# A change to a kernel

A Trainium2 kernel in raw Bass. Each change is traced through the code before it is run; then its result is given, and at the end why.

## The inputs

From the reference program:

~~~python
kernel_name = 'mk_dlrm_tower_d1_rec_r8_2d8ee4'
~~~

The reference program's inputs, by name, type and shape:

~~~text
dense_ctx: float32 [2048, 16]
ids: int32 [2048, 16]
tbl_0: float32 [12500, 16]
tbl_1: float32 [1250, 16]
tbl_2: float32 [1250, 16]
tbl_3: float32 [125000, 16]
tbl_4: float32 [1000, 16]
tbl_5: float32 [1250, 16]
tbl_6: float32 [12500, 16]
tbl_7: float32 [1000, 16]
tbl_8: float32 [12500, 16]
tbl_9: float32 [125000, 16]
tbl_10: float32 [1000, 16]
tbl_11: float32 [12500, 16]
tbl_12: float32 [1250, 16]
tbl_13: float32 [1000, 16]
tbl_14: float32 [125000, 16]
tbl_15: float32 [1000, 16]
r_x0: float32 [2048, 39, 16]
W_top1: float32 [272, 512]
b_top1: float32 [512]
W_top2: float32 [512, 256]
b_top2: float32 [256]
W_top3: float32 [256, 1]
L0_rec_w: float32 [16, 16, 16]
L0_rec_alpha: float32 [624, 16]
L0_rec_hv: float32 [16, 16, 1]
~~~

## The kernel

This version passes the check below.

~~~python
from contextlib import ExitStack
import concourse.bass as bass
from concourse import mybir
B, F, S, D, K = 2048, 39, 16, 16, 16
P = 128
HB = 256
NH = B // HB
CH = 2 * HB
NCH = B // CH
UNITS = 2 * ((F + 7) // 8)
BT = CH // P
NT = B // P
FT = (F + 7) // 8
HP = D // 2
QH = HP // 2
CW = 8
ZW = 2 * K
H1, H2 = 512, 256
VOCAB = [12500, 1250, 1250, 125000, 1000, 1250, 12500, 1000, 12500, 125000, 1000, 12500, 1250, 1000, 125000, 1000]
TP = 125
HOT = [4, 1, 2, 5, 12, 7, 10, 13, 15]
N_FIRST = 4
KT = {f: VOCAB[f] // TP for f in HOT}
KT_AT = {f: sum(KT[g] for g in HOT[:n]) for n, f in enumerate(HOT)}
KT_ALL = sum(KT.values())
PACKS = [HOT[:N_FIRST], HOT[N_FIRST:]]
TABLE_LOADS = [[(0, 112), (112, TP)], [(0, TP)]]
PACK_K = [sum(KT[f] for f in pack) for pack in PACKS]
G = 2
GROUP = {f: KT[f] // G for f in HOT}
KINDS = [[4, 7, 10, 13, 15], [1, 2, 5, 12]]
PLACES = [GROUP[fs[0]] for fs in KINDS]
OF_KIND = slice(HOT.index(KINDS[1][0]), HOT.index(KINDS[1][-1]) + 1)
assert HOT[OF_KIND] == KINDS[1] and all(GROUP[f] == PLACES[kind] for kind in range(2) for f in KINDS[kind])
MASK_ORDER = KINDS[0] + KINDS[1]
MASK_AT = {f: sum(GROUP[g] for g in MASK_ORDER[:n]) for n, f in enumerate(MASK_ORDER)}
N_MASK = sum(GROUP.values())
N_PLACES = max(PLACES)
SIZES = [(0, len(HOT), -G), (0, len(HOT), -1)]
ROUND = float(3 << 22)
def runs(fs):
    found, at = [], 0
    while at < len(fs):
        end = at + 1
        while end < len(fs) and (end == at + 1 or fs[end] - fs[end - 1] == fs[at + 1] - fs[at]):
            end += 1
        found.append((at, end - at, fs[at + 1] - fs[at] if end > at + 1 else 1))
        at = end
    return found
FRONT_FILLS = [[[1, 2], [4]], [[5]], [[7, 10, 13]], [[12], [15]]]
HALF_FILLS = [[[4, 7, 10, 13]], [[15], [1, 2]], [[5, 12]]]
FILLS = [(_n, _runs) for _n in range(8) for _runs in (FRONT_FILLS if _n == 0 else HALF_FILLS)]
FIRST_FILLS = {_n: 0 if _n == 0 else len(FRONT_FILLS) + (_n - 1) * len(HALF_FILLS) for _n in range(9)}
def width(fs):
    return sum(GROUP[f] for f in fs) * D
def spans(fill_runs):
    found = []
    for fs in fill_runs:
        if found and MASK_AT[fs[0]] == MASK_AT[found[-1][-1]] + GROUP[found[-1][-1]]:
            found[-1] = found[-1] + fs
        else:
            found.append(fs)
    return found
assert all(2 * sum(map(width, _runs)) <= 512 for _n, _runs in FILLS)
UH = FT
UNIT_OF = [0, 1, 4, 2, 3]
FILL_OF = [0, 0, 1, 2, 2]
FILL_STEPS = [[0, 1], [2], [3, 4]]
FILL_BLOCKS = [[0, 1], [4], [2, 3]]
X_TILES = 3
STEP_TILE = [0, 0, 1, 2, 2]
LAST_STEP = [1, 2, 4]
TILE_LOADS = [1, 2, 1]
TILE_ROWS = [32, 16, 32]
TILE_AT = [0, 64, 32]
X_ROWS = sum(TILE_ROWS)
NX = 5
NPROD = 4
Y_TILES, QT = 4, 32
GATHERED = [[[f for f in fs if f not in HOT] for fs in ([0, 1, 2, 3, 4, 5, 6], [13, 14, 15], [7, 8, 9, 10, 11, 12])] for n in range(NH)]
FILL_PACK = [max([p for p, pack in enumerate(PACKS[:2]) for f in pack if f < top]) for top in (7, 16, 16)]
def _windows():
    found = []
    for ft in range(FT):
        fs = range(8 * ft, min(8 * ft + 8, F))
        found.append(next((base, inner) for base in range(S * D) for inner in range(4, 9)
                          if all(0 <= 256 * f // F - (base + 13 * (f % 8 // 2) + inner * (f % 2))
                                 and (256 * f + 255) // F - (base + 13 * (f % 8 // 2) + inner * (f % 2)) < CW
                                 for f in fs)))
    return found
WINDOWS = _windows()
def window_start(f):
    base, inner = WINDOWS[f // 8]
    return base + 13 * (f % 8 // 2) + inner * (f % 2)
EC = max(window_start(f) for f in range(8 * FT)) + CW
assert max(window_start(f) for f in range(16)) + CW <= 7 * D and min(window_start(f) for f in range(32, F)) >= 13 * D
AT_IDENT, AT_H_MASK, AT_K_MASK, AT_ROW = 0, P, 3 * P, 3 * P + K
N_CONSTS = AT_ROW + len(SIZES)
STEPS = UH * NH
BEFORE = -1
PLANE_STEPS = {1: [1, 1], 2: [4, 5], 3: [7, 8], **{n: [UH * (n - 1) - 4, UH * (n - 1) - 3] for n in range(4, NH)}}
PICK_STEPS = {1: [2, 2, 3], 2: [6, 7, 7], 3: [9, 10, 11], **{n: [UH * (n - 1) - 2, UH * (n - 1) - 1, UH * (n - 1)] for n in range(4, NH)}}
KEEP_STEPS = {1: [2, 3, 3], 2: [7, 8, 8], 3: [10, 11, 12], **{n: [UH * (n - 1) - 1, UH * (n - 1), UH * (n - 1) + 1] for n in range(4, NH)}}
PLANES, PICKS, KEEPS = {}, {}, {}
for _n in range(1, NH):
    for _g in range(G):
        PLANES.setdefault(PLANE_STEPS[_n][_g], []).append((_n, _g))
    for _i in range(3):
        PICKS.setdefault(PICK_STEPS[_n][_i], []).append(FIRST_FILLS[_n] + _i)
        KEEPS.setdefault(KEEP_STEPS[_n][_i], []).append(FIRST_FILLS[_n] + _i)
def planes_by(n):
    return G * (n + 2)
def kept_at(n, p):
    return 2 * p + 2 if n == 0 else FIRST_FILLS[n + 1]
PE_IDS = 4
JOBS = {BEFORE: [("ids", n, j) for n in range(2) for j in range(0, len(HOT), 2)]}
for _n in range(2, PE_IDS):
    for _j in range(0, len(HOT), 2):
        JOBS.setdefault(2 * _n - 3 + _j // 5, []).append(("ids", _n, _j))
FIRST_JOBS = N_FIRST // 2
IDS_JOBS = (len(HOT) + 1) // 2
for _n in range(NH):
    for _t, _job in [(0, ("l1", _n, 0)), (1, ("l1", _n, 1)), (2, ("l2", _n, 0)), (4, ("l2", _n, 1)), (5, ("l3", _n, 0))]:
        JOBS.setdefault(min(UH * (_n + 1) + _t, STEPS), []).append(_job)
for _s in range(UH, STEPS + 1):
    JOBS.get(_s, []).sort(key=lambda job: job[1])
ALL_JOBS = [job for s in sorted(JOBS) for job in JOBS[s]]
JOB_AT = {job: n for n, job in enumerate(ALL_JOBS)}
def last_ids(n):
    return max(JOB_AT[job] for job in JOB_AT if job[:2] == ("ids", n))
IDLE_TURNS = {(0, 1): 4, (0, 2): 10, (1, 0): 10}
CONTRACTS = {2: [0, 1], 3: [2], 4: [3], 5: [4]}
for _n in range(1, NH):
    CONTRACTS[UH * _n + 3] = [UH * _n, UH * _n + 1, UH * _n + 2]
    CONTRACTS[UH * _n + 5] = [UH * _n + 3, UH * _n + 4]
GATHERS_AFTER = [-1, 1, 2]
def x0_loads(tile):
    return sum(TILE_LOADS[was % X_TILES] for was in range(tile % NX, tile + 1, NX))
CB = 8
CW1, CX = H1 // CB, B // CB
def program(nc, t):
    fp32, bf16, fp16, i32 = mybir.dt.float32, mybir.dt.bfloat16, mybir.dt.float16, mybir.dt.int32
    ALU, ACT = mybir.AluOpType, mybir.ActivationFunctionType
    AX = mybir.AxisListType
    ctx = ExitStack()
    with ctx:
        def sb(name, shape, dt):
            return ctx.enter_context(nc.sbuf_tensor(name, shape, dt))
        def sem(name):
            return ctx.enter_context(nc.semaphore(name))
        banks = [ctx.enter_context(nc.psum_tensor(f"bank{n}", [P, 512], fp32)) for n in range(8)]
        win_bank, o_bank, z_bank, t_bank = banks[0:3], banks[3:5], banks[5], banks[6:8]
        consts = sb("consts", [P, N_CONSTS], fp32)
        ident = consts[:, AT_IDENT:AT_IDENT + P]
        h8_mask = consts[:, AT_H_MASK:AT_H_MASK + 2]
        h4_mask = sb("h4_mask", [P, 2], fp32)
        k_mask = consts[:, AT_K_MASK:AT_K_MASK + K]
        alpha = sb("alpha", [P, FT, K], fp32)
        row_of = sb("row_of", [P, len(SIZES)], fp32)
        id8 = sb("id8", [len(HOT), len(HOT)], fp32)
        of_kind = sb("of_kind", [len(HOT), 1], fp32)
        inverse = sb("inverse", [len(HOT), 1], fp32)
        places = sb("places", [P, N_PLACES], fp32)
        ids_q = sb("ids_q", [len(HOT), B], fp32)
        id_q = sb("id_q", [P, NT, len(HOT)], fp32)
        id_r = sb("id_r", [P, NT, len(HOT)], fp32)
        mask = sb("mask", [P, NT, N_MASK], fp32)
        masked = sb("masked", [P, 2, 512], fp32)
        alpha_r = sb("alpha_r", [P, 2, FT, K], fp32)
        alpha_p = sb("alpha_p", [P, FT, 3, 3 * K], bf16)
        w_hv = sb("w_hv", [P, 2, D + 1], fp32)
        v_dk = sb("v_dk", [P, 2, D], fp32)
        v_diag = sb("v_diag", [P, 2, 2 * P], fp32)
        m_w = sb("m_w", [P, UH, 2 * P], fp32)
        table = sb("table", [TP, KT_ALL, D], fp32)
        parts = sb("parts", [TP, 3, KT_ALL, D], bf16)
        ids_all = sb("ids_all", [P, NT, S], i32)
        ids_half = sb("ids_half", [len(HOT), B], fp16)
        pick = sb("pick", [len(HOT), len(HOT)], fp16)
        ids_b = sb("ids_b", [P, 2, len(HOT), HB], fp16)
        onehot = sb("onehot", [TP, 2, G, len(HOT), HB], bf16)
        e = sb("e", [P, NT, EC], fp32)
        e_cols = sb("e_cols", [P, 2, 2, UH * P], fp32)
        x0 = sb("x0", [P, NX, HP * HB], fp32)
        warm = sb("warm", [P, 2], fp32)
        prod = sb("prod", [P, NPROD, HP * HB], fp32)
        spare = prod[:].rearrange("p a c -> p (a c)")
        n_win = FT * D // 2 * P // 2
        at_win = 2 * HP * HB
        windows_c = spare[:, at_win:at_win + n_win].bitcast(bf16).rearrange("p (g d c) -> p g d c", g=FT, d=D // 2)
        assert at_win + n_win <= NPROD * HP * HB
        rests = [[prod[0:TP, 1, n * PACK_K[0] * D:(n + 1) * PACK_K[0] * D].rearrange("p (k d) -> p k d", d=D) for n in range(2)],
                 [spare[0:TP, at_win + n_win + n * PACK_K[1] * D:at_win + n_win + (n + 1) * PACK_K[1] * D].rearrange("p (k d) -> p k d", d=D) for n in range(2)]]
        assert at_win + n_win + 2 * PACK_K[1] * D <= NPROD * HP * HB
        zeros = sb("zeros", [P, 512], bf16)
        tower = sb("tower", [P, 10 * HB], fp32)
        h1 = tower[:, 0:4 * HB].rearrange("p (a c) -> p a c", a=H1 // P)
        h2 = tower[:, 4 * HB:6 * HB].rearrange("p (a c) -> p a c", a=H2 // P)
        z_t = tower[:, 6 * HB:10 * HB].rearrange("p (n a c) -> p n a c", n=2, a=2)
        ids_hot = tower[0:len(HOT), 0:B].bitcast(i32)
        ab_t = tower[:, 0:2 * FT * P].rearrange("p (s m) -> p s m", s=2)
        ctx_x = sb("ctx_x", [32 + D, B], fp32)
        ctx_w = sb("ctx_w", [32 + D, H1], fp32)
        w1_z = sb("w1_z", [P, 2, H1], fp32)
        w2 = sb("w2", [P, H1 // P, H2], fp32)
        b_w3 = sb("b_w3", [P, (H1 + 2 * H2) // P], fp32)
        b1, b2, w3 = b_w3[:, 0:H1 // P], b_w3[:, H1 // P:(H1 + H2) // P], b_w3[:, (H1 + H2) // P:]
        w3_col = sb("w3_col", [P, H2 // P, QT], fp32)
        y_rows = sb("y_rows", [P, 2, HB // Y_TILES], fp32)
        in_ids = sem("in_ids")
        in_ids_0 = sem("in_ids_0")
        in_ids_hot = sem("in_ids_hot")
        in_row = sem("in_row")
        in_id8 = sem("in_id8")
        ids_stored = sem("ids_stored")
        in_ids_b = {n: sem(f"in_ids_b_{n}") for n in range(PE_IDS, NH)}
        kind_set = sem("kind_set")
        places_set = sem("places_set")
        ids_scaled = sem("ids_scaled")
        place_made = sem("place_made")
        mask_made = sem("mask_made")
        w3_cleared = sem("w3_cleared")
        w3_set = sem("w3_set")
        pick_made = sem("pick_made")
        in_h4 = sem("in_h4")
        in_consts = sem("in_consts")
        in_w_hv = sem("in_w_hv")
        in_alpha = sem("in_alpha")
        in_win = [sem(f"in_win_{n}") for n in range(2)]
        in_table = [sem(f"in_table_{p}") for p in range(2)]
        in_tower = sem("in_tower")
        in_b_w3 = sem("in_b_w3")
        in_ctx = sem("in_ctx")
        in_x0 = [sem(f"in_x0_{slot}") for slot in range(NX)]
        gathered = [[sem(f"gathered_{n}_{j}") for j in range(3)] for n in range(NH)]
        y_stored = [sem(f"y_stored_{n}") for n in range(2)]
        warm_set = sem("warm_set")
        ids_cast = sem("ids_cast")
        padded = sem("padded")
        v_made = sem("v_made")
        v_spread = sem("v_spread")
        alpha_split = sem("alpha_split")
        alpha_rest = sem("alpha_rest")
        table_split = sem("table_split")
        table_left = sem("table_left")
        zeros_set = sem("zeros_set")
        ab_summed = sem("ab_summed")
        alpha_cleared = sem("alpha_cleared")
        ab_t_kept = sem("ab_t_kept")
        m_summed = sem("m_summed")
        m_kept = sem("m_kept")
        hot_made = sem("hot_made")
        rows_picked = sem("rows_picked")
        rows_masked = sem("rows_masked")
        rows_kept = sem("rows_kept")
        e_spread = sem("e_spread")
        win_turned = sem("win_turned")
        prod_made = sem("prod_made")
        z_summed = sem("z_summed")
        z_kept = sem("z_kept")
        t_filled = sem("t_filled")
        t_emptied = sem("t_emptied")
        N_TOWER_LOADS, N_CTX_LOADS = 2, 4
        block = ctx.enter_context(nc.Block())
        ab_bank = [win_bank[1], win_bank[1], win_bank[2], win_bank[2], win_bank[2]]
        M_SUMS = [([4], win_bank[1]), ([0, 1], z_bank), ([2, 3], win_bank[2])]
        ab_at, in_bank = [0, P, 0, P, 2 * P], [2, 2, 5, 5, 5]
        def fill_at(n, j):
            return 3 * n + j
        def parts_of(p, n):
            return parts[:, n, KT_AT[PACKS[p][0]]:KT_AT[PACKS[p][0]] + PACK_K[p], :]
        ids_rows = t["ids_half"].rearrange("s b -> (s b)")[0:len(HOT) * B].rearrange("(n f b) -> n f b", n=NH, b=HB)
        @block.sync
        def _(sp):
            def load_x0(tile):
                n, j = divmod(tile, X_TILES)
                row = n * X_ROWS + TILE_AT[j]
                if tile >= NX:
                    was_n, was_j = divmod(tile - NX, X_TILES)
                    sp.wait_ge(prod_made, was_n * UH + LAST_STEP[was_j] + 1)
                loads = TILE_LOADS[j]
                for i in range(loads):
                    sp.dma_start(x0[i:P:loads, tile % NX, :], t["x0"][row:row + TILE_ROWS[j], :].unsqueeze(1).to_broadcast(
                        [TILE_ROWS[j], P // (TILE_ROWS[j] * loads), HP * HB])).then_inc(in_x0[tile % NX], 16)
            def load_table(p):
                for f in PACKS[p]:
                    rows = t[f"tbl_{f}"].rearrange("(r k) d -> r (k d)", r=TP)
                    for lo, hi in TABLE_LOADS[p]:
                        sp.dma_start(table[lo:hi, KT_AT[f]:KT_AT[f] + KT[f], :].rearrange("r k d -> r (k d)"), rows[lo:hi, :]
                                     ).then_inc(in_table[p], 16)
            def load_ids(n):
                sp.wait_ge(hot_made, planes_by(n - 2))
                sp.dma_start(ids_b[:, n % 2, :, :].rearrange("p f b -> p (f b)"), ids_rows[n].rearrange("f b -> (f b)").unsqueeze(0)
                             .to_broadcast([P, len(HOT) * HB])).then_inc(in_ids_b[n], 16)
            def load_ctx():
                rows = t["w1_ctx"].rearrange("(r a) c -> r a c", a=CB)
                for at in (0, 32):
                    sp.dma_start(ctx_x[at:at + D, :].rearrange("r (a c) -> r a c", a=CB), rows[:, :, CW1:]).then_inc(in_ctx, 16)
                    sp.dma_start(ctx_w[at:at + D, :].rearrange("r (a c) -> r a c", a=CB), rows[:, :, 0:CW1]).then_inc(in_ctx, 16)
            def store_y(n):
                sp.wait_ge(t_emptied, JOB_AT["l3", n, 0] + 1)
                sp.dma_start(t["out"][n].rearrange("(q b) -> q b", q=Y_TILES), y_rows[0:P:QT, n % 2, :]).then_inc(y_stored[n % 2], 16)
            ids = t["ids"].rearrange("(t p) f -> p t f", p=P)
            sp.dma_start(ids_all[:, 0:2, :], ids[:, 0:2, :]).then_inc(in_ids_0, 16)
            load_table(0)
            sp.dma_start(consts[:], t["consts"]).then_inc(in_consts, 16)
            sp.dma_start(w_hv[:], t["w_hv"].rearrange("(a p) h -> p a h", p=P)).then_inc(in_w_hv, 16)
            load_table(1)
            load_x0(0)
            sp.dma_start(ids_all[:, 2:, :], ids[:, 2:, :]).then_inc(in_ids, 16)
            sp.dma_start(h4_mask[:], t["consts"][0:P:2, AT_H_MASK:AT_H_MASK + 2].unsqueeze(0).to_broadcast([2, P // 2, 2])).then_inc(in_h4, 16)
            sp.wait_ge(gathered[0][0], 16 * 2 * len(GATHERED[0][0]))
            load_x0(1)
            sp.wait_ge(gathered[0][1], 16 * 2 * len(GATHERED[0][1]))
            load_x0(2)
            sp.wait_ge(gathered[0][2], 16 * 2 * len(GATHERED[0][2]))
            sp.dma_start(b_w3[:], t["b_w3"]).then_inc(in_b_w3, 16)
            load_x0(3)
            sp.wait_ge(prod_made, 2)
            load_ctx()
            sp.dma_start(w1_z[:], t["w1_z"].rearrange("(a p) n -> p a n", p=P)).then_inc(in_tower, 16)
            sp.wait_ge(prod_made, 4)
            load_x0(4)
            sp.dma_start(w2[:], t["w2"].rearrange("(a p) n -> p a n", p=P)).then_inc(in_tower, 16)
            sp.wait_ge(ids_cast, 2)
            sp.dma_start(ids_rows.rearrange("n f b -> f n b"), ids_half[:].rearrange("f (n b) -> f n b", b=HB)).then_inc(ids_stored, 16)
            sp.wait_ge(ids_stored, 16)
            for tile in range(NX, X_TILES * NH):
                if tile % X_TILES == 0 and PE_IDS - 1 <= tile // X_TILES < NH - 1:
                    load_ids(tile // X_TILES + 1)
                load_x0(tile)
                if tile >= 4 * X_TILES and tile % X_TILES == 0:
                    store_y(tile // X_TILES - 4)
            for n in range(NH - 4, NH):
                store_y(n)
            for n in range(2):
                sp.wait_ge(y_stored[n], 16 * NH // 2)
        @block.gpsimd
        def _(pool):
            pool.wait_ge(in_ids_0, 16)
            for n in range(NH):
                if n == 1:
                    pool.wait_ge(in_ids, 16)
                for j in range(3):
                    if UH * (n - 1) + GATHERS_AFTER[j] > 0:
                        pool.wait_ge(prod_made, UH * (n - 1) + GATHERS_AFTER[j])
                    for f in GATHERED[n][j]:
                        for tile in range(2 * n, 2 * n + 2):
                            nc.gpsimd.indirect_dma_start(
                                out=e[:, tile, f * D:(f + 1) * D], out_offset=None, in_=t[f"tbl_{f}"][:, :],
                                in_offset=bass.IndirectOffsetOnAxis(ap=ids_all[:, tile, f:f + 1], axis=0)
                            ).then_inc(gathered[n][j], 16)
        @block.vector
        def _(dve):
            def make_plane(n, g, pack=None):
                lo, hi = (0, len(HOT)) if pack is None else (N_FIRST * pack, N_FIRST if pack == 0 else len(HOT))
                if g == 0 and n >= PE_IDS:
                    dve.wait_ge(in_ids_b[n], 16)
                elif g == 0:
                    dve.wait_ge(t_emptied, FIRST_JOBS if pack == 0 else last_ids(n) + 1)
                if g == 0 and n >= 2:
                    dve.wait_ge(rows_picked, FIRST_FILLS[n - 1])
                nc.vector.tensor_scalar(onehot[:, n % 2, g, lo:hi, :], ids_b[0:TP, n % 2, lo:hi, :],
                                        row_of[0:TP, 0:1], float(g), ALU.subtract, ALU.is_equal).then_inc(hot_made, 1)
            def mask_rows(i):
                n, fill = FILLS[i]
                dve.wait_ge(rows_picked, i + 1)
                if i in (0, FIRST_FILLS[1]):
                    dve.wait_ge(mask_made, 1 if i == 0 else 2)
                if i >= 2:
                    dve.wait_ge(rows_kept, i - 1)
                at = 0
                for fs in spans(fill):
                    cols, places_in = slice(at, at + 2 * width(fs)), width(fs) // D
                    on = bass.AP(mask, 2 * n * N_MASK + MASK_AT[fs[0]], [[NT * N_MASK, P], [N_MASK, 2], [1, places_in], [0, D]])
                    made = nc.vector.tensor_tensor(masked[:, i % 2, cols].rearrange("p (t m d) -> p t m d", t=2, d=D),
                                                   o_bank[i % 2][:, cols].rearrange("p (t m d) -> p t m d", t=2, d=D), on, ALU.mult)
                    at += 2 * width(fs)
                made.then_inc(rows_masked, 1)
            def sum_rows(i):
                n, fill = FILLS[i]
                dve.wait_ge(rows_masked, i + 1)
                span_at = 0
                for span in spans(fill):
                    at = span_at
                    for fs in fill:
                        if fs[0] not in span:
                            continue
                        m, apart = GROUP[fs[0]], fs[1] - fs[0] if len(fs) > 1 else 1
                        src = bass.AP(masked, i % 2 * 512 + at, [[2 * 512, P], [width(span), 2], [m * D, len(fs)], [1, D], [D, m]])
                        dst = bass.AP(e, 2 * n * EC + fs[0] * D, [[NT * EC, P], [EC, 2], [apart * D, len(fs)], [1, D]])
                        made = nc.vector.tensor_reduce(dst, src, AX.X, ALU.add)
                        at += width(fs)
                    span_at += 2 * width(span)
                made.then_inc(rows_kept, 1)
            def keep_rows(i):
                mask_rows(i)
                sum_rows(i)
            def split_off(p, n):
                ks = slice(KT_AT[PACKS[p][0]], KT_AT[PACKS[p][0]] + PACK_K[p])
                dve.wait_ge(table_split, 3 * p + n + 1)
                nc.vector.tensor_tensor(rests[p][n], table[:, ks, :] if n == 0 else rests[p][0], parts_of(p, n),
                                        ALU.subtract).then_inc(table_left, 1)
            def group_ids(at, lo, hi):
                nc.vector.tensor_scalar(ids_q[:, lo:hi], ids_hot[:, lo:hi], inverse[:], -0.45, ALU.mult, ALU.add).then_inc(ids_scaled, 1)
                dve.wait_ge(ids_scaled, at + 1)
                nc.vector.tensor_scalar(ids_half[:, lo:hi], ids_q[:, lo:hi], ROUND, -ROUND, ALU.add, ALU.add).then_inc(ids_cast, 1)
            def make_mask(at, lo, hi):
                every = [(m, KINDS[kind], first, number, apart, sum(map(len, KINDS[:kind]))) for kind, m in enumerate(PLACES)
                         for first, number, apart in runs(KINDS[kind])]
                for m, fs, first, number, apart, col in every:
                    ids = ids_all[:, lo:hi, fs[first]:fs[first] + (number - 1) * apart + 1:apart]
                    made = nc.vector.tensor_scalar(id_q[:, lo:hi, col + first:col + first + number], ids, 1.0 / m, -0.45, ALU.mult, ALU.add)
                made.then_inc(place_made, 1)
                dve.wait_ge(place_made, 3 * at + 1)
                nc.vector.tensor_scalar(id_r[:, lo:hi, :], id_q[:, lo:hi, :], ROUND, -ROUND, ALU.add, ALU.add).then_inc(place_made, 1)
                dve.wait_ge(place_made, 3 * at + 2)
                for m, fs, first, number, apart, col in every:
                    ids = ids_all[:, lo:hi, fs[first]:fs[first] + (number - 1) * apart + 1:apart]
                    cols = slice(col + first, col + first + number)
                    made = nc.vector.scalar_tensor_tensor(id_q[:, lo:hi, cols], id_r[:, lo:hi, cols], -float(m), ids, ALU.mult, ALU.add)
                made.then_inc(place_made, 1)
                dve.wait_ge(place_made, 3 * at + 3)
                for kind, m in enumerate(PLACES):
                    nf = len(KINDS[kind])
                    col = kind * len(KINDS[0])
                    made = nc.vector.tensor_tensor(
                        mask[:, lo:hi, MASK_AT[KINDS[kind][0]]:MASK_AT[KINDS[kind][0]] + nf * m].rearrange("p t (f m) -> p t f m", m=m),
                        id_q[:, lo:hi, col:col + nf].unsqueeze(3).to_broadcast([P, hi - lo, nf, m]),
                        places[:, 0:m].unsqueeze(1).unsqueeze(1).to_broadcast([P, hi - lo, nf, m]), ALU.is_equal)
                made.then_inc(mask_made, 1)
            nc.vector.memset(zeros[:], 0.0).then_inc(zeros_set, 1)
            nc.vector.memset(warm[:], 0.0).then_inc(warm_set, 1)
            nc.vector.memset(e[:, :, S * D:], 0.0).then_inc(padded, 1)
            nc.vector.memset(w3_col[:], 0.0).then_inc(w3_cleared, 1)
            nc.vector.memset(alpha_p[:], 0.0).then_inc(alpha_cleared, 1)
            dve.wait_ge(in_id8, 16)
            nc.vector.tensor_copy(pick[:], id8[:]).then_inc(pick_made, 1)
            nc.vector.tensor_reduce(of_kind[:], id8[:, OF_KIND], AX.X, ALU.add).then_inc(kind_set, 1)
            dve.wait_ge(kind_set, 1)
            nc.vector.tensor_scalar(inverse[:], of_kind[:], 1.0 / PLACES[1] - 1.0 / PLACES[0], 1.0 / PLACES[0], ALU.mult, ALU.add).then_inc(kind_set, 1)
            for place in range(N_PLACES):
                made = nc.vector.memset(places[:, place:place + 1], float(place))
            made.then_inc(places_set, 1)
            dve.wait_ge(kind_set, 2)
            dve.wait_ge(in_ids_hot, 16)
            group_ids(0, 0, HB)
            group_ids(1, HB, B)
            dve.wait_ge(in_alpha, 16)
            dve.wait_ge(alpha_cleared, 1)
            for n in range(3):
                src = alpha[:] if n == 0 else alpha_r[:, n - 1, :, :]
                if n > 0:
                    dve.wait_ge(alpha_rest, n)
                nc.vector.tensor_copy(alpha_p[:, :, n, K:2 * K], src).then_inc(alpha_split, 1)
                if n < 2:
                    dve.wait_ge(alpha_split, n + 1)
                    nc.vector.tensor_tensor(alpha_r[:, n, :, :], src, alpha_p[:, :, n, K:2 * K], ALU.subtract).then_inc(alpha_rest, 1)
            dve.wait_ge(in_row, 16)
            for g in range(G):
                make_plane(0, g, 0)
            split_off(0, 0)
            dve.wait_ge(in_ids_0, 16)
            dve.wait_ge(places_set, 1)
            make_mask(0, 0, 2)
            split_off(0, 1)
            for g in range(G):
                make_plane(0, g, 1)
            dve.wait_ge(in_consts, 16)
            dve.wait_ge(v_made, 1)
            for a in range(2):
                made = nc.vector.tensor_tensor(
                    v_diag[:, a, :].rearrange("p (g k h) -> p g k h", g=HP, k=K),
                    v_dk[:, a, :].rearrange("p (g h) -> p g h", g=HP).unsqueeze(2).to_broadcast([P, HP, K, 2]),
                    k_mask.unsqueeze(1).unsqueeze(3).to_broadcast([P, HP, K, 2]), ALU.mult)
            made.then_inc(v_spread, 1)
            keep_rows(0)
            keep_rows(1)
            for n in range(2):
                split_off(1, n)
            dve.wait_ge(in_ids, 16)
            make_mask(1, 2, NT)
            def multiply(s):
                n, g = divmod(s, UH)
                tile = n * X_TILES + STEP_TILE[g]
                j = FILL_OF[g]
                dve.wait_ge(in_x0[tile % NX], 16 * x0_loads(tile))
                dve.wait_ge(win_turned, fill_at(n, j) + 1)
                if s >= NPROD:
                    dve.wait_ge(z_summed, s - NPROD + 1)
                elif s == 1:
                    dve.wait_ge(table_split, 3)
                elif s > 1:
                    dve.wait_ge(ab_summed, FT - 3 + s)
                    dve.wait_ge(table_split, 6)
                at = FILL_STEPS[j].index(g) * HB
                nc.vector.tensor_tensor(
                    prod[:, s % NPROD, :].rearrange("p (q b) -> p q b", q=HP), x0[:, tile % NX, :].rearrange("p (q b) -> p q b", q=HP),
                    win_bank[j][:, at:at + HB].unsqueeze(1).to_broadcast([P, HP, HB]), ALU.mult).then_inc(prod_made, 1)
            for s in range(STEPS):
                multiply(s)
                for i in KEEPS.get(s, []):
                    keep_rows(i)
                if s == 1:
                    keep_rows(2)
                    keep_rows(3)
                for plane in PLANES.get(s, []):
                    make_plane(*plane)
                if s == 4:
                    dve.wait_ge(in_b_w3, 16)
                    dve.wait_ge(w3_cleared, 1)
                    nc.vector.tensor_copy(w3_col[:, :, 0:1], w3.unsqueeze(2)).then_inc(w3_set, 1)
        @block.scalar
        def _(act):
            def empty(job):
                kind, n, m = job
                src = t_bank[JOB_AT[job] % 2]
                act.wait_ge(t_filled, JOB_AT[job] + 1)
                if kind == "ids":
                    if n >= 2 and m == 0:
                        act.wait_ge(hot_made, planes_by(n - 2))
                    hi = min(m + 2, len(HOT))
                    made = nc.scalar.copy(ids_b[0:TP, n % 2, m:hi, :].rearrange("p f b -> p (f b)"), src[0:TP, 0:(hi - m) * HB])
                elif kind == "l1":
                    for i in range(2):
                        block = m + 2 * i
                        made = nc.scalar.activation(h1[:, block, :], src[:, i * HB:(i + 1) * HB], ACT.Relu, bias=b1[:, block:block + 1])
                elif kind == "l2":
                    made = nc.scalar.activation(h2[:, m, :], src[:, 0:HB], ACT.Relu, bias=b2[:, m:m + 1])
                else:
                    if n >= 2:
                        act.wait_ge(y_stored[n % 2], 16 * (n // 2))
                    made = nc.scalar.copy(y_rows[:, n % 2, :], src[:, 0:HB // Y_TILES])
                made.then_inc(t_emptied, 1)
            def spread_e(n, j):
                act.wait_ge(rows_kept, kept_at(n, FILL_PACK[j]))
                for i in range(j + 1):
                    act.wait_ge(gathered[n][i], 16 * 2 * len(GATHERED[n][i]))
                if n >= 2:
                    act.wait_ge(win_turned, fill_at(n - 2, j) + 1)
                if n == 0 and j == 1:
                    act.wait_ge(padded, 1)
                for ft in FILL_BLOCKS[j]:
                    base, inner = WINDOWS[ft]
                    for lo in range(2):
                        src = bass.AP(e, 2 * n * EC + base + inner * lo, [[NT * EC, P], [EC, 2], [13, 4], [0, 2], [1, CW]])
                        dst = bass.AP(e_cols, n % 2 * 2 * UH * P + ft * P + 2 * CW * lo,
                                      [[4 * UH * P, P], [UH * P, 2], [4 * CW, 4], [CW, 2], [1, CW]])
                        made = nc.scalar.copy(dst, src)
                made.then_inc(e_spread, 1)
            def keep_ab(ft):
                act.wait_ge(ab_summed, in_bank[ft])
                if ft == 0:
                    act.wait_ge(ids_cast, 2)
                src = ab_bank[ft][:, ab_at[ft]:ab_at[ft] + P].rearrange("p (s m c) -> p s m c", s=2, c=CW)
                for a in range(2):
                    made = nc.scalar.copy(ab_t[:, :, ft * P:(ft + 1) * P].rearrange("p s (m h c) -> p s m h c", h=2, c=CW)[:, a],
                                          src[:, a].unsqueeze(2).to_broadcast([P, 8, 2, CW]))
                made.then_inc(ab_t_kept, 1)
            def keep_part(p, n):
                if n == 0:
                    act.wait_ge(in_table[p], 16 * len(TABLE_LOADS[p]) * len(PACKS[p]))
                    left = table[:, KT_AT[PACKS[p][0]]:KT_AT[PACKS[p][0]] + PACK_K[p], :]
                else:
                    act.wait_ge(table_left, 2 * p + n)
                    left = rests[p][n - 1]
                nc.scalar.copy(parts_of(p, n), left).then_inc(table_split, 1)
            def keep_z(n):
                act.wait_ge(z_summed, UH * (n + 1))
                nc.scalar.copy(z_t[:, n % 2, :, :].rearrange("p a c -> p (a c)"), z_bank[:]).then_inc(z_kept, 1)
            def cut_m(n, mask):
                units, bank = M_SUMS[n]
                act.wait_ge(m_summed, n + 1)
                for h in range(2):
                    made = nc.scalar.activation(
                        m_w[:, units[0]:units[-1] + 1, :].rearrange("p u (a h) -> p (u a) h", h=2)[:, :, h],
                        bank[:, 0:len(units) * 2 * P].rearrange("p (a h) -> p a h", h=2)[:, :, h], ACT.Copy, scale=mask[:, h:h + 1])
                made.then_inc(m_kept, 1)
            act.dma_start(ids_hot, t["ids_t"][0:len(HOT), :]).then_inc(in_ids_hot, 16)
            act.dma_start(id8[:], t["consts"][0:len(HOT), 0:len(HOT)]).then_inc(in_id8, 16)
            act.dma_start(row_of[:], t["consts"][:, AT_ROW:AT_ROW + len(SIZES)]).then_inc(in_row, 16)
            act.dma_start(alpha[:], t["alpha"].rearrange("(g p) k -> p g k", p=P)).then_inc(in_alpha, 16)
            act.wait_ge(warm_set, 1)
            nc.scalar.activation(warm[:, 1:2], warm[:, 0:1], ACT.Identity)
            act.dma_start(windows_c[:, 0:2], t["windows_c"][:, 0:2].bitcast(bf16)).then_inc(in_win[0], 16)
            act.dma_start(windows_c[:, 2:], t["windows_c"][:, 2:].bitcast(bf16)).then_inc(in_win[1], 16)
            for job in JOBS[BEFORE][:FIRST_JOBS]:
                empty(job)
            keep_part(0, 0)
            for job in JOBS[BEFORE][FIRST_JOBS:IDS_JOBS - 1]:
                empty(job)
            keep_part(0, 1)
            empty(JOBS[BEFORE][IDS_JOBS - 1])
            act.wait_ge(in_w_hv, 16)
            for a in range(2):
                made = nc.scalar.activation(v_dk[:, a, :], w_hv[:, a, 0:D], ACT.Copy, scale=w_hv[:, a, D:D + 1])
            made.then_inc(v_made, 1)
            keep_part(0, 2)
            for ft in range(FT):
                keep_ab(ft)
            keep_part(1, 0)
            spread_e(0, 0)
            keep_part(1, 1)
            act.wait_ge(in_consts, 16)
            act.wait_ge(in_h4, 16)
            cut_m(0, h8_mask)
            empty(JOBS[BEFORE][IDS_JOBS])
            keep_part(1, 2)
            cut_m(1, h4_mask[:])
            for job in JOBS[BEFORE][IDS_JOBS + 1:IDS_JOBS + 3]:
                empty(job)
            cut_m(2, h4_mask[:])
            for job in JOBS[BEFORE][IDS_JOBS + 3:]:
                empty(job)
            for s in range(STEPS):
                n, g = divmod(s, UH)
                jobs = JOBS.get(s, [])
                if g == 0 and n > 1:
                    empty(jobs[0])
                    jobs = jobs[1:]
                if g == 0 and n > 0:
                    keep_z(n - 1)
                if g in (0, 1):
                    spread_e(n, g + 1)
                elif g == 3 and n + 1 < NH:
                    spread_e(n + 1, 0)
                if s == UH:
                    act.wait_ge(in_b_w3, 16)
                for job in jobs:
                    empty(job)
            empty(JOBS[STEPS][0])
            keep_z(NH - 1)
            for job in JOBS[STEPS][1:]:
                empty(job)
        @block.tensor
        def _(pe):
            def fill_t(job):
                kind, n, m = job
                at = JOB_AT[job]
                out = t_bank[at % 2]
                if at >= 2:
                    pe.wait_ge(t_emptied, at if kind == "l1" and m == 0 else at - 1)
                if kind == "ids":
                    pe.wait_ge(ids_cast, 1 if n == 0 else 2)
                    for f in range(m, min(m + 2, len(HOT))):
                        made = nc.tensor.matmul(out[0:TP, (f - m) * HB:(f - m + 1) * HB], pick[:, f:f + 1].to_broadcast([len(HOT), TP]),
                                                ids_half[:, n * HB:(n + 1) * HB], start=True, stop=True)
                elif kind == "l1":
                    if m == 0:
                        for block in range(H1 // P):
                            rows = slice(32 * (block % 2), 32 * (block % 2) + D)
                            nc.tensor.matmul(t_bank[(at + block) % 2][:, block // 2 * HB:(block // 2 + 1) * HB],
                                             ctx_w[rows, block * P:(block + 1) * P], ctx_x[rows, n * HB:(n + 1) * HB],
                                             start=block < 2, stop=False, skip_group_check=True)
                        pe.wait_ge(z_kept, n + 1)
                    for i in range(2):
                        w = slice((m + 2 * i) * P, (m + 2 * i + 1) * P)
                        for a in range(2):
                            made = nc.tensor.matmul(out[:, i * HB:(i + 1) * HB], w1_z[:, a, w], z_t[:, n % 2, a, :],
                                                    start=False, stop=a == 1, skip_group_check=True)
                elif kind == "l2":
                    for k in (0, 2, 1, 3):
                        if m == 0:
                            pe.wait_ge(t_emptied, JOB_AT["l1", n, k % 2] + 1)
                        made = nc.tensor.matmul(out[:, 0:HB], w2[:, k, m * P:(m + 1) * P], h1[:, k, :], start=k == 0, stop=k == 3)
                else:
                    yw = HB // Y_TILES
                    if n == 0:
                        pe.wait_ge(w3_set, 1)
                    for k in range(H2 // P):
                        pe.wait_ge(t_emptied, JOB_AT["l2", n, k] + 1)
                        for q in range(Y_TILES):
                            made = nc.tensor.matmul(out[q * QT:(q + 1) * QT, 0:yw], w3_col[:, k, :], h2[:, k, q * yw:(q + 1) * yw],
                                                    start=k == 0, stop=k == H2 // P - 1)
                made.then_inc(t_filled, 1)
            def pick_rows(i):
                n, fill = FILLS[i]
                if n == 0:
                    pe.wait_ge(hot_made, G if i < 2 else 2 * G)
                else:
                    pe.wait_ge(hot_made, planes_by(n))
                if i >= 2:
                    pe.wait_ge(rows_masked, i - 1)
                at, first = 0, True
                for fs in spans(fill):
                    for tile in range(2):
                        for f in fs:
                            m = GROUP[f]
                            for g in range(G):
                                for part in range(3):
                                    made = nc.tensor.matmul(o_bank[i % 2][:, at:at + m * D], onehot[:, n % 2, g, HOT.index(f), tile * P:(tile + 1) * P],
                                                            parts[:, part, KT_AT[f] + g * m:KT_AT[f] + (g + 1) * m, :], start=first,
                                                            stop=g == G - 1 and part == 2, skip_group_check=True)
                                    first = False
                            at += m * D
                made.then_inc(rows_picked, 1)
            def turn_windows(n, j):
                if n == 0 and j > 0:
                    pe.wait_ge(m_kept, 1 if j == 1 else 3)
                if n > 0:
                    pe.wait_ge(prod_made, UH * (n - 1) + FILL_STEPS[j][-1] + 1)
                for _ in range(IDLE_TURNS.get((n, j), 0)):
                    nc.tensor.transpose(win_bank[j][:, 0:P], ident, ident)
                pe.wait_ge(e_spread, fill_at(n, j) + 1)
                at = FILL_BLOCKS[j][0] * P
                for i in range(len(FILL_STEPS[j])):
                    for bt in range(2):
                        if len(FILL_STEPS[j]) == 2:
                            src = e_cols[:, n % 2, bt, at + i:at + 2 * P:2]
                        else:
                            src = e_cols[:, n % 2, bt, at:at + P]
                        made = nc.tensor.transpose(win_bank[j][:, i * HB + bt * P:i * HB + (bt + 1) * P], src, ident)
                made.then_inc(win_turned, 1)
            def contract(s):
                n, g = divmod(s, UH)
                if g == 0 and n > 0:
                    pe.wait_ge(z_kept, n)
                if n == 0 and g in (0, 3):
                    pe.wait_ge(m_kept, 2 if g == 0 else 3)
                pe.wait_ge(prod_made, s + 1)
                for hp in range(HP):
                    a, q = divmod(hp, QH)
                    made = nc.tensor.matmul(z_bank[q * ZW:(q + 1) * ZW, a * HB:(a + 1) * HB], m_w[:, UNIT_OF[g], hp * ZW:(hp + 1) * ZW],
                                            prod[:, s % NPROD, hp * HB:(hp + 1) * HB], start=g == 0 and a == 0, stop=g == UH - 1,
                                            skip_group_check=True)
                made.then_inc(z_summed, 1)
            def sum_ab(ft):
                for part in range(3):
                    for odd in range(2):
                        for q in range(QH):
                            made = nc.tensor.matmul(
                                ab_bank[ft][q * 2 * K:(q + 1) * 2 * K, ab_at[ft]:ab_at[ft] + P],
                                alpha_p[:, ft, part, (1 - odd) * K:(3 - odd) * K], windows_c[:, ft, 2 * q + odd, :],
                                start=part == 0 and odd == 0 and ab_at[ft] == 0, stop=part == 2 and odd == 1, skip_group_check=True)
                made.then_inc(ab_summed, 1)
            def sum_m(n):
                units, bank = M_SUMS[n]
                for i, g in enumerate(units):
                    for a in range(2):
                        if g < 4:
                            w = ab_t[:, a, g // 2 * 2 * P + g % 2:(g // 2 + 1) * 2 * P:2]
                        else:
                            w = ab_t[:, a, 4 * P:]
                        made = nc.tensor.matmul(bank[:, i * 2 * P:(i + 1) * 2 * P], w, v_diag[:, a, :], start=a == 0, stop=a == 1)
                made.then_inc(m_summed, 1)
            pe.wait_ge(zeros_set, 1)
            for _ in range(6):
                nc.tensor.matmul(win_bank[0][:], zeros[:, 0:P], zeros[:], start=True, stop=True)
            pe.wait_ge(pick_made, 1)
            for job in JOBS[BEFORE][:IDS_JOBS]:
                fill_t(job)
            pe.wait_ge(alpha_split, 3)
            pe.wait_ge(in_win[0], 16)
            sum_ab(0)
            sum_ab(1)
            pe.wait_ge(in_win[1], 16)
            for ft in range(2, FT):
                sum_ab(ft)
            pe.wait_ge(table_split, 3)
            pick_rows(0)
            pick_rows(1)
            pe.wait_ge(in_consts, 16)
            pe.wait_ge(v_spread, 1)
            pe.wait_ge(ab_t_kept, FT)
            sum_m(0)
            turn_windows(0, 0)
            fill_t(JOBS[BEFORE][IDS_JOBS])
            pe.wait_ge(table_split, 6)
            pick_rows(2)
            pick_rows(3)
            sum_m(1)
            for job in JOBS[BEFORE][IDS_JOBS + 1:IDS_JOBS + 3]:
                fill_t(job)
            sum_m(2)
            for job in JOBS[BEFORE][IDS_JOBS + 3:]:
                fill_t(job)
            for s in range(STEPS):
                n, g = divmod(s, UH)
                if s == 2:
                    for unit in CONTRACTS[2]:
                        contract(unit)
                    for i in PICKS[2]:
                        pick_rows(i)
                if s == 4:
                    for unit in CONTRACTS[4]:
                        contract(unit)
                if s == 1 or g == 2:
                    turn_windows(n, g)
                elif g == 4 and n + 1 < NH:
                    turn_windows(n + 1, 0)
                fills = PICKS.get(s, []) if s > 2 else []
                units = CONTRACTS.get(s, []) if s not in (0, 2, 4) else []
                if s == UH * (NH - 1):
                    contract(units[0])
                    units = units[1:]
                for job in JOBS.get(s, []):
                    if job[0] == "l3":
                        fill_t(job)
                for unit in units:
                    contract(unit)
                if g in (1, 3):
                    for i in fills:
                        pick_rows(i)
                if s == UH:
                    pe.wait_ge(in_ctx, 16 * N_CTX_LOADS)
                    pe.wait_ge(in_tower, 16 * N_TOWER_LOADS)
                for job in JOBS.get(s, []):
                    if job[0] != "l3":
                        fill_t(job)
                if g == 0 and n > 0:
                    turn_windows(n, 1)
                if g not in (1, 3):
                    for i in fills:
                        pick_rows(i)
            contract(CONTRACTS[STEPS][0])
            fill_t(JOBS[STEPS][0])
            contract(CONTRACTS[STEPS][1])
            for job in JOBS[STEPS][1:]:
                fill_t(job)
def _constants():
    import numpy as np
    part = np.arange(P)
    windows_c = np.zeros((P, FT, D // 2, 2, 8, CW), np.uint16)
    for f in range(F):
        for g in range(256):
            j, d = divmod(g, D)
            windows_c[(f % 8) * 16 + j, f // 8, d // 2, d % 2, f % 8, (256 * f + g) // F - window_start(f)] = 0x3F80
    h_mask = ((part[:, None] // CW) % 2 == np.arange(2 * P)[None, :] % 2).astype(np.float32)
    k_mask = (part[:, None] % K == np.arange(K)[None, :]).astype(np.float32)
    first_row = -part[:, None] * np.array([size for _, _, size in SIZES], np.float32)
    return {"windows_c": windows_c.reshape(P, FT, D // 2, P),
            "consts": np.concatenate([np.eye(P, dtype=np.float32), h_mask, k_mask, first_row], axis=1, dtype=np.float32)}
def kernel(**inputs):
    import numpy as np
    import concourse.bacc as bacc
    from concourse.bass_utils import run_bass_kernel_spmd
    a = {name: np.asarray(value) for name, value in inputs.items()}
    w1 = a["W_top1"]
    x0 = np.concatenate([a["r_x0"], np.zeros((B, 8 * FT - F, D), np.float32)], axis=1)
    x0 = x0.reshape(2 * NCH, HB, FT, 8, HP, 2).transpose(0, 2, 3, 5, 4, 1)
    arrays = _constants()
    arrays.update({f"tbl_{f}": a[f"tbl_{f}"] for f in range(S)})
    arrays.update({
        "ids": a["ids"], "ids_t": a["ids"].T[HOT + [f for f in range(S) if f not in HOT]],
        "x0": x0.reshape(NCH * UNITS * 2 * CW, HP * HB),
        "alpha": np.concatenate([a["L0_rec_alpha"], np.zeros((P * FT - S * F, K), np.float32)]),
        "w_hv": np.concatenate([a["L0_rec_w"].transpose(2, 0, 1), a["L0_rec_hv"].transpose(1, 0, 2)], axis=2)
                .reshape(D // 2, 2, K, D + 1).transpose(1, 0, 2, 3).reshape(D * K, D + 1),
        "w1_z": w1[0:K * D].reshape(K, HP, 2, H1).transpose(1, 0, 2, 3).reshape(K * D, H1),
        "w1_ctx": np.concatenate([w1[K * D:].reshape(P, CW1), a["dense_ctx"].T.reshape(P, CX)], axis=1), "w2": a["W_top2"],
        "b_w3": np.concatenate([a["b_top1"].reshape(H1 // P, P), a["b_top2"].reshape(H2 // P, P),
                                a["W_top3"].reshape(H2 // P, P)]).T,
    })
    arrays = {f"{name}_dram": np.ascontiguousarray(value) for name, value in arrays.items()}
    nc = bacc.Bacc("TRN2", target_bir_lowering=False, num_devices=1)
    t = {name.removesuffix("_dram"): nc.dram_tensor(name, value.shape, mybir.dt.from_np(value.dtype), kind="ExternalInput").ap()
         for name, value in arrays.items()}
    t["ids_half"] = nc.dram_tensor("ids_half_dram", (S, B), mybir.dt.float16).ap()
    t["w1_ctx_parts"] = nc.dram_tensor("w1_ctx_parts_dram", (3, D, CB, CW1 + CX), mybir.dt.bfloat16).ap()
    out = nc.dram_tensor("out_dram", (B, 1), mybir.dt.float32, kind="ExternalOutput").ap()
    t["out"] = out.rearrange("(c b) o -> c (b o)", c=2 * NCH)
    program(nc, t)
    return run_bass_kernel_spmd(nc, [arrays], core_ids=[0]).results[0]["out_dram"]
~~~

## The check

Each version is built for the chip and then run in the instruction-level simulator with its race detector on. The run must end, and the outputs must be finite and agree with the reference within bounds. A version can fail by a data race, a semaphore race, a deadlock, NaN or inf, wrong values, a read of memory that it has not written, or a refusal by the build. The simulator fills memory that was never written with NaN and refuses most reads of bytes that still belong to an earlier tile.

## Change 1, to the kernel above

~~~diff
--- before.py
+++ after.py
@@ -112,7 +112,7 @@
     return G * (n + 2)
 def kept_at(n, p):
     return 2 * p + 2 if n == 0 else FIRST_FILLS[n + 1]
-PE_IDS = 4
+PE_IDS = 2
 JOBS = {BEFORE: [("ids", n, j) for n in range(2) for j in range(0, len(HOT), 2)]}
 for _n in range(2, PE_IDS):
     for _j in range(0, len(HOT), 2):
~~~

### Trace

1. The diff has one hunk: `PE_IDS` goes from 4 to 2. The printed users of the name are:
   - `for _n in range(2, PE_IDS)`, which adds "ids" jobs and is now empty.
   - `in_ids_b = {n: ... for n in range(PE_IDS, NH)}`, now keys 2..7.
   - `make_plane`, which for `n >= PE_IDS` waits on `in_ids_b[n]`.
   - The sync loop guard `PE_IDS - 1 <= tile // X_TILES < NH - 1`.

   The buffers touched are `ids_b`, `t_bank` and the DRAM `ids_rows`. The semaphores are `in_ids_b`, `t_filled`, `t_emptied` and `hot_made`.

2. Job table. `JOBS[BEFORE]` still holds n = 0 and 1, five jobs each (j = 0,2,4,6,8), indices 0..9. The ten jobs for n = 2 and 3 at steps 1..4 vanish, so `("l1", 0, 0)` moves from index 20 to 10, the same parity of `t_bank`. Its `fill_t` waits `t_emptied` ≥ 10, which the ten BEFORE jobs supply. Is any list now empty where code indexes it? `empty(jobs[0])` runs for g == 0 and n > 1; at s = 10 the list is `l3` of n = 0, then `l1` of n = 1, so it is not empty. `JOBS[STEPS]` is untouched. This closes.

3. `last_ids(n)`. It is reached only where `n >= PE_IDS` is false, so only n = 0 and 1, which have jobs. `last_ids(0)` = 4 and `last_ids(1)` = 9 as before. In `empty`, the branch `if n >= 2 and m == 0` for "ids" is dead now. No `max` of an empty sequence occurs, so the Python construction closes.

4. New ids loads. Blocks 2..7 must now come by DMA into slot `n % 2`. The loop is `for tile in range(NX, X_TILES * NH)`, i.e. 5..23. The guard needs `tile % 3 == 0` and 1 <= tile // 3 < 7.
   - tile 5: 5 % 3 = 2, no load.
   - tile 6: tile // 3 = 2, `load_ids(3)`.
   - tile 9: `load_ids(4)`; 12: 5; 15: 6; 18: 7.
   - tile 21: tile // 3 = 7, refused.

   The trip that would issue `load_ids(2)` is tile 3, where 3 // 3 = 1. Does the loop visit tile 3? It starts at 5; tiles 0..4 are loaded by explicit `load_x0` calls before the loop. No other call of `load_ids` is printed. With the old value, the first trip was tile 9, giving `load_ids(4)`, so all of 4..7 were covered.

5. Consumer. `PLANE_STEPS[2]` = [4, 5], so after `multiply(4)` the vector queue reaches `make_plane(2, 0)`. There g == 0 and 2 >= 2 hold, so it does `dve.wait_ge(in_ids_b[2], 16)`. The only increment of `in_ids_b[n]` is `.then_inc(in_ids_b[n], 16)` in `load_ids(n)`, never run for n = 2. The value stays 0. The wait cannot be met on any schedule.

6. Does the vector engine get that far? Before s = 4 it needs x0 tiles 0..2, `win_turned` 1..3, `ab_summed`, `table_split` and the n = 1 planes at s = 1. Those planes wait `t_emptied` ≥ `last_ids(1) + 1` = 10, supplied by BEFORE jobs. `multiply(4)` needs `z_summed` ≥ 1, given by `contract(0)` at tensor step 2. So the wait is reached.

7. Could a race appear earlier? Sync's `load_ids(3)` waits `hot_made` ≥ `planes_by(1)` = 6. The planes give 2 + 2 + 2 = 6 after block 1, so the readers of slot 1 are finished. Scalar's writes to slot 1 precede those readers through `t_emptied` 10. The DRAM source is ordered by `ids_stored` ≥ 16, the full count which the Trainium skill, on DMA, treats as all data landed. `hot_made` is incremented by the vector engine alone, and `in_ids_b[3]` has one incrementer. This closes without a race.

8. Spread of the stall. `prod_made` stops at 5. Sync passes tile 7, which needs 5, and stops at tile 8, whose predecessor tile 3 needs 5 + 1 + 1 = 7. Scalar can run `keep_z(0)` and spread block 1; `h1` overwrites `ab_t` only after `cut_m(2)` has waited `m_summed` 3. `l1` of block 0 reads loaded context and `z_t` behind `z_kept`. The tensor engine halts on later `prod_made` waits. Nothing in that stretch reads the missing block.

9. The fault that is certain is the missing producer of `in_ids_b[2]`: the lowered bound names a tile which the loop's start skips. No printed race or refusal comes before it. The forecast is a hang at `make_plane(2, 0)`.

Verdict before the run: it deadlocks (chance of passing: 2 in 100).

### Result

The version deadlocked.

~~~text
DeadlockException: Deadlock detected!
simulate(): machine quiescent with 8 timeline(s) still parked — deadlock:
  Core 0: DVE is stuck at I-675 (EventSemaphore, just before kernel.py:363): in_ids_b_2 (Sem106) is 0 and must be >= 16. Nothing found on this core adds to it.
  Core 0: PE is stuck at I-1820 (EventSemaphore, just before kernel.py:691): hot_made (Sem177) is 6 and must be >= 8. DVE I-676 (TensorScalarPtr, kernel.py:363) would add 1, but comes 1 instruction after I-675, where DVE is stuck; 11 more instructions would add to it.
  Core 0: PL is stuck at I-275 (RegisterMove, just before kernel.py:349): prod_made (Sem183) is 5 and must be >= 6. DVE I-683 (TensorTensor, kernel.py:497) would add 1, but comes 5 instructions after I-675, where DVE is stuck; 34 more instructions would add to it.
  Core 0: ACT is stuck at I-1055 (Activation, kernel.py:527): t_filled (Sem186) is 11 and must be >= 12. PE I-1873 (Matmult, kernel.py:659) would add 1, but comes 52 instructions after I-1820, where PE is stuck; 38 more instructions would add to it.
  Core 0: SP is stuck at I-102 (DMACopy, kernel.py:283): prod_made (Sem183) is 5 and must be >= 7. DVE I-683 (TensorTensor, kernel.py:497) would add 1, but comes 5 instructions after I-675, where DVE is stuck; 34 more instructions would add to it.
~~~

## Trying a fix

Steps 4 and 5 already found it: DVE waits for `in_ids_b_2` at 16, and the missing adder is `load_ids(2)`, whose tile 3 lies before `NX` = 5. A repair must issue that load after `ids_stored`; directly before the loop is the earliest such place.

~~~diff
--- before.py
+++ after.py
@@ -326,4 +326,6 @@
             sp.dma_start(ids_rows.rearrange("n f b -> f n b"), ids_half[:].rearrange("f (n b) -> f n b", b=HB)).then_inc(ids_stored, 16)
             sp.wait_ge(ids_stored, 16)
+            for n in range(PE_IDS, 3):
+                load_ids(n)
             for tile in range(NX, X_TILES * NH):
                 if tile % X_TILES == 0 and PE_IDS - 1 <= tile // X_TILES < NH - 1:
~~~

`range(PE_IDS, 3)` gives block 2 alone; the loop still gives 3 to 7. The load waits for `hot_made` at `planes_by(0)` = 4, so both packs of block 0 have read slot 0, and those planes followed the scalar writes. `multiply(0)` comes after these four planes, so sync's earlier wait for `prod_made` 4 covers this one and no cycle arises. The main remaining risk is a fault past step 4 which the hang hid; the shifted job indices keep their bank parity. Chance of passing: 93 in 100.

The patched version passed the check.

The run confirms that the added load feeds the wait and the check found no second fault behind the hang; the patched version was not run on a chip. The patch cures the fault and keeps `PE_IDS = 2`. It adds no waiting of its own, since `prod_made` at 4 already implies its `hot_made` count. The load could also be issued inside the loop, before tile 8, where sync would park.

## Why change 1 failed

The rule comes from the code, and the message confirms it: each wait on `in_ids_b[n]` needs a `load_ids(n)` that is issued. Before the change, "ids" jobs spread blocks 2 and 3, so the loop could start past tile 3, whose trip would issue `load_ids(2)`, and its guard could refuse tile 6, without leaving a wait unfed.

A chip would hang too: the Trainium skill's page on debugging hangs lists unsatisfiable semaphore waits as a cause. That was not run.

The trace in hindsight. Steps 4 and 5 decided it.

Step 8 is false in "The tensor engine halts on later `prod_made` waits". It stops on `hot_made`, which is 6 and must reach 8. At s = 6 there are no contractions, and the first pick of block 2 waits for `planes_by(2)` = 8 ahead of that step's `("l1", 0, 1)` fill. That also explains the scalar engine at `t_filled` 11 of 12.

Step 8 is right about `prod_made` 5 and about sync, stopped at tile 8 needing 7. Step 6's claim that the wait is reached is settled by I-675. No race was reported before the stall, in keeping with step 7, nor in the patched version, which ran on past it.

To carry over. When a constant moves the boundary between two producers of a block, list every block's wait and find the line that issues its load; where that line stands in a loop, check that neither the loop's bounds nor its guard skips that block.
